# A change to a kernel

A Trainium2 kernel in Tile for eight cores. Each change is traced through the code before it is run; then its result is given, and at the end why.

## The inputs

From the reference program:

~~~python
kernel_name = 'mk_conv_attn_hybrid_d2_conv_nchw128_r4_6133c3'
~~~

The reference program's inputs, by name, type and shape, before any split over the cores:

~~~text
x: bfloat16 [16, 32, 56, 56]
L0_conv_w2: bfloat16 [32, 32, 1, 3]
L0_conv_p6w: bfloat16 [1, 32, 7, 1]
L0_conv_w7: bfloat16 [32, 1, 1, 5]
L0_conv_w8: bfloat16 [32, 1, 5, 5]
L0_conv_p9w: bfloat16 [1, 1, 7, 32]
L1_attn_Wq: bfloat16 [32, 32]
L1_attn_bq: bfloat16 [32]
L1_attn_Wk: bfloat16 [32, 32]
L1_attn_bk: bfloat16 [32]
L1_attn_Wv: bfloat16 [32, 32]
L1_attn_bv: bfloat16 [32]
L1_ffn_router_w: bfloat16 [32, 8]
L1_ffn_router_b: bfloat16 [8]
L1_ffn_expert_w: bfloat16 [8, 32, 32]
L1_ffn_expert_b: bfloat16 [8, 32]
~~~

## The kernel

This version passes the check below. Parts that the changes do not touch are left out, as marked.

~~~python
import ml_dtypes
import numpy as np
import concourse.bass as bass
import concourse.tile as tile
from concourse import mybir
AF = mybir.ActivationFunctionType
ALU = mybir.AluOpType
AX = mybir.AxisListType
BF = mybir.dt.bfloat16
F32 = mybir.dt.float32
I32 = mybir.dt.int32
C = 32
NB = 4
TB = 784
W = 56
R = 14
HALO = 4
PW = 68
XSW = 64
HC = 0.375
T2W = 60
NCH = 7
CN = [128] * 6 + [16]
NWARM = 40
TOP, BURST, KEEP = 850, 5000, 1600
GUARD = 4900.0
def input_shard_spec():
    return {"x": (("core_a", "core_b", "hbm"), None, None, None)}
def _consts():
# ... lines 30 to 58 left out
    for a in parts:
        offs.append((o, o + a.shape[1]))
        o += a.shape[1]
    return np.concatenate(parts, 1).astype(ml_dtypes.bfloat16), offs
def _sel():
    sel = np.zeros((32, 8, 128), np.float32)
    for q in range(4):
        for e in range(8):
            sel[8 * q + e, e, 32 * q:32 * q + 32] = 1.0
    return sel.astype(ml_dtypes.bfloat16)
def kernel(tc, ins, outs):
# ... lines 70 to 75 left out
    V, A, P_, PE, SY = nc.vector, nc.scalar, nc.gpsimd, nc.tensor, nc.sync
    from contextlib import ExitStack
    with ExitStack() as es:
# ... lines 79 to 83 left out
        psU = es.enter_context(tc.psum_pool(name="psU", bufs=1))
        psM = es.enter_context(tc.psum_pool(name="psM", bufs=1))
        def r4(ap, n=4):
            return ap.unsqueeze(1).to_broadcast([ap.shape[0], n, ap.shape[1]])
        def b3(ap):
            return ap.rearrange("p (b f) -> p b f", b=4)
        def bc(ap, n):
            return ap.unsqueeze(2).to_broadcast([ap.shape[0], ap.shape[1], n])
        def r3(ap, n=4):
            return ap.unsqueeze(2).to_broadcast([ap.shape[0], ap.shape[1], n, ap.shape[2]])
        xrs = [sp.tile([128, 22, W], BF, name=f"xr{s}") for s in range(2)]
        xws = [sp.tile([128, XSW, W], BF, name=f"xw{s}") for s in range(2)]
        XG = sp.tile([128, 22, PW], BF, name="XG")
        XS = sp.tile([128, XSW, XSW], BF, name="XS")
        T2 = sp.tile([128, 20, T2W], BF, name="T2")
        tb = sp.tile([128, 896], F32, name="tb")
        sqt = sp.tile([128, 28, 33], F32, name="sqt")
        def load_xr(s, engs):
            for b in (0, 1, 2, 3):
                r0, r1 = max(0, 14 * b - HALO), min(56, 14 * b + R + HALO)
                d0 = r0 - (14 * b - HALO)
                engs[b].dma_start(out=xrs[s][32 * b:32 * b + 32, d0:d0 + (r1 - r0), :], in_=x[s, :, r0:r1, :])
        def load_xw(s, engs):
            for q in range(4):
                v = q % 2
                engs[q].dma_start(out=xws[s][32 * q:32 * q + 32, 4 - 2 * v:60 - 2 * v, :], in_=x[s, :, :, :])
        one = cp.tile([128, 1], F32, name="one")
        V.memset(one[:], 1.0)
        junk = cp.tile([128, 1], F32, name="junk")
        A.activation(junk[:], one[:], AF.Exp)
        load_xr(0, [SY, SY, A, A])
        cst = cp.tile([128, cnp.shape[1]], BF, name="cst")
# ... lines 116 to 118 left out
        w2n = cp.tile([32, 32, 3], BF, name="w2n")
        A.dma_start(out=w2n[:], in_=ins["L0_conv_w2"].rearrange("o c h w -> o c (h w)"))
        wx = cp.tile([128, 7, 7], BF, name="wx")
        P_.memset(wx[:], 0.0)
        wdw = cp.tile([32, 12], BF, name="wdw")
        SY.dma_start(out=wdw[:, 0:5], in_=ins["L0_conv_w7"].rearrange("c o h w -> c (o h w)"))
        SY.dma_start(out=wdw[:, 5:12], in_=ins["L0_conv_p6w"].rearrange("o c k z -> (o c) (k z)"))
        p9 = cp.tile([128, 7, 32], BF, name="p9")
# ... lines 127 to 132 left out
        wqk = cp.tile([32, 64], BF, name="wqk")
        SY.dma_start(out=wqk[:, 0:32], in_=ins["L1_attn_Wq"][:, :])
        SY.dma_start(out=wqk[:, 32:64], in_=ins["L1_attn_Wk"][:, :])
        bqt = cp.tile([1, 32], BF, name="bqt")
        SY.dma_start(out=bqt[:], in_=ins["L1_attn_bq"][:].unsqueeze(0))
        wcat = cp.tile([32, 296], BF, name="wcat")
        bcat = cp.tile([1, 296], BF, name="bcat")
# ... lines 140 to 145 left out
        SEL = cp.tile([32, 8, 128], BF, name="SEL")
# ... lines 147 to 166 left out
        KT = [sp.tile([128, 896], BF, name=f"KT{s}") for s in range(2)]
        KT2 = [sp.tile([32, 2, 64], BF, name=f"KT2{s}") for s in range(2)]
        TTA = [sp.tile([128, 2, 32], BF, name=f"TTA{s}") for s in range(2)]
        TT = [sp.tile([128, 28, 32], BF, name=f"TT{s}") for s in range(2)]
        TR = [sp.tile([128, 28, 32], F32, name=f"TR{s}") for s in range(2)]
        TBB = [sp.tile([128, 896], BF, name=f"TBB{s}") for s in range(2)]
        tlo = sp.tile([128, 896], BF, name="tlo")
        QR = [sp.tile([128, 7, 512], BF, name=f"QR{s}") for s in range(2)]
        QM = [sp.tile([128, 4, 64], BF, name=f"QM{s}") for s in range(2)]
        UB = [sp.tile([128, 896], BF, name=f"UB{s}") for s in range(2)]
# ... lines 177 to 182 left out
        def rsqrt(v, n, pre):
            yi = wk.tile([128, n], I32, name=pre + "yi")
            V.tensor_scalar(yi[:], v.bitcast(I32), -0.5, 1597463007.0, op0=ALU.mult, op1=ALU.add)
            y = yi[:].bitcast(F32)
            a = wk.tile([128, n], F32, name=pre + "ra")
            V.tensor_tensor(a[:], y, y, op=ALU.mult)
            z = wk.tile([128, n], F32, name=pre + "rz")
            V.tensor_tensor(z[:], a[:], v, op=ALU.mult)
            w = wk.tile([128, n], F32, name=pre + "rw")
            V.scalar_tensor_tensor(w[:], z[:], -10.0 / 3.0, z[:], op0=ALU.add, op1=ALU.mult)
            o = wk.tile([128, n], F32, name=pre + "ro")
            V.scalar_tensor_tensor(o[:], w[:], 5.0, y, op0=ALU.add, op1=ALU.mult)
            return o[:]
        class Banks:
            def __init__(self, fast):
                self.fast, self.k, self.t, self.pre = fast, 0, None, []
            def get(self):
                if self.pre:
                    return self.pre.pop(0)
                k = self.k % self.fast if self.fast else 6
                self.k += 1
                if k in (0, 3):
                    self.t = psS.tile([128, 3, 512], F32, name="S3")
                if k < 6:
                    return self.t[:, k % 3, :]
                m = psM.tile([128, 512], F32, name="M")
                return m[:]
        Kc = {}
        load = [0]
        Kc["W2"] = cp.tile([128, 3, 128], BF, name="W2")
        V.memset(Kc["W2"][:], 0.0)
        wz = cp.tile([128, 512], BF, name="wz")
        V.memset(wz[:], 0.0)
        wps = psM.tile([128, 512], F32, name="M")
# ... lines 217 to 219 left out
        def prep_a(bk):
            Kc["CMf"] = CMf = cp.tile([128, 128], F32, name="CMf")
            V.tensor_copy(CMf[:], CM)
        def prep_b(bk):
            w2r = cp.tile([32, 3, 4, 32], BF, name="w2r")
            V.tensor_copy(w2r[:], r3(w2n[:].rearrange("o c j -> o j c")))
            b = bk.get()
            for j in range(3):
                PE.matmul(b[:, 32 * j:32 * j + 32], w2r[:, j, :, :].rearrange("p a b -> p (a b)"), ID[0:32, 0:32],
                          start=True, stop=True)
            W2 = Kc["W2"]
            for q in range(4):
                A.copy(W2[32 * q:32 * q + 32, :, 32 * q:32 * q + 32], b[32 * q:32 * q + 32, 0:96].rearrange("p (j o) -> p j o", j=3))
        def prep_c(bk):
            Kc["IDF"] = IDF = cp.tile([128, 128], F32, name="IDF")
# ... lines 235 to 237 left out
            Kc["wd4"] = wd4 = cp.tile([128, 12], F32, name="wd4")
            V.tensor_copy(wd4[:], b[:, 0:12])
            Kc["W8"] = W8 = cp.tile([128, 9, 32], BF, name="W8")
# ... lines 241 to 243 left out
            Kc["W7"] = W7 = cp.tile([128, 5, 128], BF, name="W7")
            P_.tensor_tensor(W7[:], r4(ID, 5), bc(wd4[:, 0:5], 128), op=ALU.mult)
            sc = -1.0 / (np.sqrt(3136.0) * np.sqrt(224.0))
            pm = cp.tile([128, 7, 32], F32, name="pm")
            V.scalar_tensor_tensor(pm[:], p9[:], float(sc), bc(wd4[:, 5:12], 32), op0=ALU.mult, op1=ALU.mult)
            Kc["PM"] = PM = cp.tile([128, 7, 4, 32], F32, name="PM")
# ... lines 250 to 252 left out
            Kc["CTF"] = CTF = cp.tile([128, 128], F32, name="CTF")
            V.tensor_copy(CTF[:], CTR)
        def prep_d():
            tl = psS.tile([128, 3, 512], F32, name="S3")
            t2 = tl[:, 2, :]
            b0 = tl[:, 0, :]
            PE.matmul(b0[:, 0:296], D4[0:32, :], wcat[:], start=True, stop=False)
            PE.matmul(b0[:, 0:296], E0[0:1, :], bcat[:], start=False, stop=True)
            b1 = tl[:, 1, :]
            PE.matmul(b1[0:32, 0:32], wqk[:, 0:32], DI[0:32, 0:32], start=True, stop=False)
            PE.matmul(b1[0:32, 0:32], bqt[:], E0[0:1, 0:32], start=False, stop=True)
            PE.matmul(b1[0:32, 32:64], wqk[:, 0:32], DI[0:32, 32:64], start=True, stop=True)
            PE.matmul(b1[0:32, 64:128], wqk[:, 32:64], DI[0:32, :], start=True, stop=True)
            qkT = cp.tile([32, 128], F32, name="qkT")
            V.tensor_copy(qkT[:], b1[0:32, 0:128])
            qT4 = cp.tile([32, 128], F32, name="qT4")
            V.tensor_copy(b3(qT4[:]), r4(qkT[:, 0:32]))
            b = t2[:, 0:128]
            PE.matmul(b[:, 0:128], qT4[:], r4(qkT[:, 64:96]), start=True, stop=True)
            Gf = cp.tile([128, 128], F32, name="Gf")
            V.scalar_tensor_tensor(Gf[:], b[:, 0:128], float(1 / np.sqrt(32.0)), GM, op0=ALU.mult, op1=ALU.mult)
            Kc["bmf"] = bmf = cp.tile([128, 4], F32, name="bmf")
            V.tensor_copy(bmf[:], b3(BM)[:, :, 0])
            Kc["GB"] = GB = cp.tile([128, 4, 128], BF, name="GB")
            P_.tensor_tensor(GB[:], r4(Gf[:]), bc(bmf[:], 128), op=ALU.mult)
            qs = cp.tile([32, 33], F32, name="qs")
            V.tensor_scalar(qs[:, 0:32], qkT[:, 32:64], 8.0, None, op0=ALU.mult)
            V.tensor_scalar(qs[:, 32:33], qkT[:, 0:1], float(np.sqrt(2.0)), None, op0=ALU.mult)
            b = t2[:, 128:512]
            PE.matmul(b[0:33, 0:32], qs[:], qkT[:, 96:128], start=True, stop=True)
            bs = cp.tile([33, 32], F32, name="bs")
            V.tensor_copy(bs[:], b[0:33, 0:32])
            V.tensor_tensor(bs[:], bs[:], bs[:], op=ALU.mult)
            PE.matmul(b[0:1, 64:96], Kc["CTF1"][0:33, :], bs[:], start=True, stop=True)
            bsum = cp.tile([1, 2], F32, name="bsum")
            V.tensor_reduce(bsum[:, 0:1], b[0:1, 64:96], axis=AX.X, op=ALU.add)
            flag = cp.tile([1, 1], I32, name="flag")
            V.tensor_scalar(flag[:], bsum[:, 0:1], GUARD, None, op0=ALU.is_gt)
            Kc["flag"] = flag
            wv = cp.tile([128, 32], F32, name="wv")
            rm = cp.tile([128, 1], F32, name="rm")
            V.tensor_reduce(rm[:], b0[:, 0:32], axis=AX.X, op=ALU.add)
            V.tensor_scalar(rm[:], rm[:], 1.0 / 32, None, op0=ALU.mult)
            V.tensor_scalar(wv[:], b0[:, 0:32], rm[:], None, op0=ALU.subtract)
            Kc["Wv"] = Wv = cp.tile([128, 4, 34], BF, name="Wv")
            V.tensor_tensor(Wv[:, :, 0:32], r4(wv[:]), b3(BM), op=ALU.mult)
            V.tensor_copy(Wv[:, :, 32], DEN)
            V.tensor_scalar(Wv[:, :, 33], bmf[:], rm[:], None, op0=ALU.mult)
            Kc["Wr"] = Wr = cp.tile([128, 4, 8], F32, name="Wr")
            wrt = cp.tile([128, 8], F32, name="wrt")
            V.tensor_tensor(wrt[:], b0[:, 32:40], TIE, op=ALU.add)
            V.tensor_tensor(Wr[:], r4(wrt[:]), b3(BM)[:, :, 0:8], op=ALU.mult)
            Kc["Wh"] = Wh = cp.tile([128, 32], BF, name="Wh")
            P_.tensor_copy(Wh[:], Wr[:].rearrange("p a b -> p (a b)"))
            Kc["Wl"] = Wl = cp.tile([128, 32], BF, name="Wl")
            P_.tensor_tensor(Wl[:], Wr[:].rearrange("p a b -> p (a b)"), Wh[:], op=ALU.subtract)
            Kc["WE"] = WE = cp.tile([128, 8, 128], BF, name="WE")
            wec = cp.tile([128, 256], BF, name="wec")
            A.copy(wec[:], b0[:, 40:296])
            P_.tensor_tensor(WE[:].rearrange("p e (a b) -> p e a b", a=4), r3(wec[:].rearrange("p (e c) -> p e c", e=8)),
                             b3(BM).unsqueeze(1).to_broadcast([128, 8, 4, 32]), op=ALU.mult)
        Kc["CTF1"] = one
        ready = set()
        def prologue(s, safe=False):
            first = s == 0 and not safe
            w7 = first
            xr, xw = xrs[s], xws[s]
            if not first and not safe:
                load_xr(s, [SY] * 4)
                load_xw(s, [SY] * 4)
                yield "d", 6
            bk = Banks(7 if first else 0)
            def cpy(o, i, act):
                if first and act:
                    A.copy(o, i)
                else:
                    V.tensor_copy(o, i)
            st = wk.tile([128, 2, 6], F32, name="st")
# ... lines 331 to 333 left out
            mv = wk.tile([128, 2], F32, name="mv")
            V.bn_aggr(mv[:], st[:].rearrange("p a b -> p (a b)"))
            V.scalar_tensor_tensor(mv[:, 1:2], mv[:, 0:1], mv[:, 0:1], mv[:, 1:2], op0=ALU.mult, op1=ALU.add)
            if first:
                prep_a(bk)
            else:
# ... lines 340 to 342 left out
            me = wk.tile([128, 2], F32, name="me")
            V.tensor_copy(me[:], b[:, 0:2])
            nv = wk.tile([128, 1], F32, name="nv")
            V.scalar_tensor_tensor(nv[:], me[:, 0:1], me[:, 0:1], me[:, 1:2], op0=ALU.mult, op1=ALU.subtract)
            vv = wk.tile([128, 1], F32, name="vv")
            V.tensor_scalar(vv[:], nv[:], -1.0, 1e-5, op0=ALU.mult, op1=ALU.add)
            rq = rsqrt(vv[:], 1, "gn")
            rs = wk.tile([128, 1], F32, name="rs")
            V.tensor_scalar(rs[:], rq, HC, None, op0=ALU.mult)
            nb = wk.tile([128, 1], F32, name="nb")
# ... lines 353 to 356 left out
            xg = XG
            if first:
                prep_b(bk)
            W2 = Kc["W2"]
            yield "p", 3
            def stacked(h):
                o, i = XS[64 * h:64 * h + 64, 2:60, 4 - 2 * h:60 - 2 * h], xw[64 * h:64 * h + 64, 2:60, :]
                V.tensor_scalar(o, i, rs[64 * h:64 * h + 64], nb[64 * h:64 * h + 64], op0=ALU.mult, op1=ALU.add)
                P_.memset(XS[64 * h:64 * h + 32, 2:4, :], 0.0)
                P_.memset(XS[64 * h + 32:64 * h + 64, 58:60, :], 0.0)
            GT = wk.tile([124, 7, 4, 128], BF, name="GT")
            xgf = xg[:].rearrange("p r w -> p (r w)")
            for r0 in (0, 2, 4, 6):
# ... lines 370 to 377 left out
                cpy(GT[:, r0:r0 + nr, :, :].rearrange("p r g m -> p (r g m)"), b[0:124, 0:nr * 512], r0 in (2, 6))
                if r0 == 0 and first:
                    prep_c(bk)
                if r0 in (2, 4) and not first:
                    stacked(r0 // 2 - 1)
                load[0] = 512 * nr
                yield "p", 1
            for i, (q0, q1) in enumerate(((0, 7), (7, 14), (14, 20))):
                b = bk.get()
                n = (q1 - q0) * W
                for j in range(3):
                    PE.matmul(b[:, 0:n], W2[:, j, :], xg[:, 1 + q0:1 + q1, 3 + j:3 + j + W], start=j == 0, stop=j == 2)
                (A.copy if first else V.tensor_copy)(T2[:, q0:q1, 2:2 + W], b[:, 0:n].rearrange("p (r w) -> p r w", w=W))
                load[0] = 1176
                yield ("p", 1) if i < 2 else ("P", 1)
            if first:
                stacked(0)
                stacked(1)
            acc = wk.tile([128, 784], F32, name="acc")
            a3 = acc[:].rearrange("p (r w) -> p r w", w=W)
            def side(i):
                for kx in ((0, 1), (2, 3), (4,))[i]:
                    V.scalar_tensor_tensor(a3, T2[:, 3:17, kx:kx + W], Kc["wd4"][:, kx:kx + 1],
                                           xr[:, HALO:HALO + R, :] if kx == 0 else a3, op0=ALU.mult, op1=ALU.add)
            b = bk.get()
            k = 0
            for r in range(7):
                for q in range(4):
                    for z in range(4):
                        PE.matmul(b[32 * z:32 * z + 32, 0:128], GT[:, r, 3, 32 * q:32 * q + 32], GT[:, r, :, 32 * q:32 * q + 32],
                                  start=k == 0, stop=k == 27)
                    k += 1
                if r % 2:
                    if not first:
                        side(r // 2)
                    load[0] = 1024
                    yield ("h", 1) if r == 5 else ("H", 1)
            GG = wk.tile([128, 7, 32], F32, name="GG")
            V.tensor_copy(GG[:, 0:4, :].rearrange("p g a -> p (g a)"), b[:, 0:128])
            V.transpose(GG[:, 4:7, :].rearrange("p g a -> p (g a)"), GG[:, 0:3, :].rearrange("p g a -> p (g a)"))
            W10 = wk.tile([128, 7, 128], BF, name="W10")
            for m0, m1 in ((0, 4), (4, 7)):
                V.tensor_tensor(W10[:, m0:m1].rearrange("p k (a b) -> p k a b", a=4), r3(GG[:, m0:m1, :]), Kc["PM"][:, m0:m1], op=ALU.mult)
            if first:
                prep_d()
                X = psS.tile([128, 3, 512], F32, name="S3")
                Y = psU.tile([128, 512], F32, name="U")
                bk.pre = [X[:, 0, :], X[:, 1, :], X[:, 2, :], Y[:]]
            load[0] = 512
            yield "P", 2
            cens, ys = [None, None], [None, None]
            GS = ((0, 3), (3, 7))
            kf = float(HC * np.sqrt(32.0))
            def conv_t2(h):
                o = oo[h]
                if w7:
                    for kx in range(5):
                        PE.matmul(o, Kc["W7"][:, kx, :], T2[:, 3 + 7 * h:10 + 7 * h, kx:kx + W], start=False, stop=False,
                                  skip_group_check=True)
                        if kx == 2:
                            load[0] = 1176
                            yield "H", 1
                for m in range(7):
                    ky = m if m < 4 else 10 - m
                    PE.matmul(o, W10[:, m, :], T2[:, ky + 7 * h:ky + 7 * h + 7, 2:2 + W], start=False, stop=m == 6,
                              skip_group_check=True)
                    if m == 2 and (not w7 or first):
                        load[0] = 1176
                        yield "h", 1
                    if w7 and not first and m in (0, 3):
                        load[0] = 1176
                        yield ("H" if m == 0 else "h"), 1
                load[0] = 1176
                tbh, TBh = tb[:, 392 * h:392 * h + 392], TBB[s][:, 392 * h:392 * h + 392]
                if w7:
                    V.tensor_tensor(tbh.rearrange("p (r w) -> p r w", w=W), o.rearrange("p (r w) -> p r w", w=W),
                                    xr[:, HALO + 7 * h:HALO + 7 * h + 7, :], op=ALU.add)
                else:
                    V.tensor_tensor(tbh, o, acc[:, 392 * h:392 * h + 392], op=ALU.add)
                P_.tensor_copy(TBh, tbh)
                f0 = 384 if first else 0
                P_.tensor_tensor(tlo[:, 392 * h + f0:392 * h + 392], tbh[:, f0:], TBh[:, f0:], op=ALU.subtract)
                yield ("P" if h == 0 and not first else "p"), 1
            oo = []
            def conv_t8(h):
                o = bk.get()[:, 0:392]
                oo.append(o)
                for k in range(9):
                    for q in range(4):
                        PE.matmul(o[32 * q:32 * q + 32], Kc["W8"][:, k, :],
                                  XS[:, 14 * q + 7 * h + 4 * (k // 3):14 * q + 7 * h + 4 * (k // 3) + 7, 4 * (k % 3):4 * (k % 3) + W],
                                  start=k == 0, stop=False, skip_group_check=True)
                    if k % 3 == 2:
                        load[0] = 1176
                        yield "H", 1
            yield from conv_t8(0)
            if not first:
                yield from conv_t2(0)
                yield from conv_t8(1)
                yield from conv_t2(1)
            def ln_a(gi):
                c0, c1 = GS[gi]
                nt = c1 - c0
                ng = 4 * nt
                b = bk.get()
                load[0] = 256 * nt
                for c in range(c0, c1):
                    bb = b[:, 128 * (c - c0):128 * (c - c0) + 128]
                    if first:
                        PE.matmul(bb, tb[:, 128 * c:128 * c + 128], Kc["CTF"][:, 0:128], start=True, stop=True)
                    else:
                        PE.matmul(bb, TBB[s][:, 128 * c:128 * c + 128], CTR, start=True, stop=False)
                        PE.matmul(bb, tlo[:, 128 * c:128 * c + 128], CTR, start=False, stop=True)
                cen = b[:, 0:128 * nt].rearrange("p (g c) -> p g c", c=32)
                sg = sqt[:, 4 * c0:4 * c1, :]
                if first:
                    A.activation(sg[:, :, 0:32], cen, AF.Square)
                else:
                    V.tensor_copy(TR[s][:, 4 * c0:4 * c1, :], cen)
                    cen = TR[s][:, 4 * c0:4 * c1, :]
                    P_.tensor_tensor(sg[:, :, 0:32], cen, cen, op=ALU.mult)
                cens[gi] = cen
                yield ("p", 1) if gi == 0 else ("d", 2)
            def ln_b(gi):
                c0, c1 = GS[gi]
                ng = 4 * (c1 - c0)
                var = wk.tile([128, ng], F32, name=f"var{gi}")
                V.tensor_reduce(var[:], sqt[:, 4 * c0:4 * c1, :], axis=AX.X, op=ALU.add)
                ys[gi] = y = rsqrt(var[:], ng, f"l{gi}")
                V.scalar_tensor_tensor(TT[s][:, 4 * c0:4 * c1, 1:32], cens[gi][:, :, 1:32], kf, bc(y, 31), op0=ALU.mult, op1=ALU.mult)
                yield "p", 1
            def ln_c(gi):
                c0, c1 = GS[gi]
                bT = bk.get().bitcast(BF)
                tt2 = TT[s][:].rearrange("p g c -> p (g c)")
                for c in range(c0, c1):
                    PE.transpose(bT[:, 128 * (c - c0):128 * (c - c0) + 128], tt2[:, 128 * c:128 * c + 128], ID)
                cpy(KT[s][:, 128 * c0:128 * c1], bT[:, 0:128 * (c1 - c0)], True)
                load[0] = 512
                yield "p", 1
            def ln_d(gi):
                c0, c1 = GS[gi]
                ng = 4 * (c1 - c0)
                ff = wk.tile([128, ng], F32, name=f"ff{gi}")
                V.tensor_scalar(ff[:], ys[gi], kf, 1.0, op0=ALU.mult, op1=ALU.add)
                V.tensor_tensor(TR[s][:, 4 * c0:4 * c1, :], cens[gi], bc(ff[:], 32), op=ALU.mult)
                yield "p", 1
            def query(c):
                b = bk.get()
                n = CN[c]
                for q in range(4):
                    PE.matmul(b[:, q * n:(q + 1) * n], Kc["GB"][:, q, :], KT[s][:, 128 * c:128 * c + n], start=True, stop=True)
                cpy(QR[s][:, c, 0:4 * n], b[:, 0:4 * n], c % 2 == 0)
                ready.add((s, "q", c))
                load[0] = 4 * n
                yield "p", 1
            def d(g):
                for _, w in g:
                    yield "d", w
            if first:
                yield from conv_t2(0)
                yield from ln_a(0)
                yield from ln_b(0)
                yield from ln_c(0)
                yield from query(0)
                bk = Banks(0)
                yield from d(ln_d(0))
                first = False
                yield "split", 0
                yield "p", 1
                yield from query(1)
                yield from conv_t8(1)
                yield from conv_t2(1)
                yield from query(2)
                yield from ln_a(1)
                yield from ln_b(1)
                yield from ln_c(1)
            else:
                yield "p", 2
                yield from ln_a(0)
                yield from ln_a(1)
                yield from d(ln_b(0))
                yield from ln_b(1)
                yield from ln_c(0)
                yield from ln_c(1)
                for c in (0, 1, 2):
                    yield from query(c)
                yield from d(ln_d(0))
            ready.add((s, "k1"))
            for q in range(4):
                V.tensor_copy(KT2[s][:, :, 16 * q:16 * q + 16], r4(KT[s][32 * q:32 * q + 32, 768:784], 2))
            yield from ln_d(1)
            b = bk.get().bitcast(BF)
            PE.transpose(b[:, 0:32], KT2[s][:].rearrange("p a b -> p (a b)"), ID[0:32, 0:32])
            V.tensor_copy(TTA[s][0:64, 0, :], b[0:64, 0:32])
            V.tensor_copy(TTA[s][64:128, 1, :], b[64:128, 0:32])
            ready.add((s, "t"))
            yield "p", 1
            for c in range(3, 7):
                yield from query(c)
            if safe:
                guard(s)
            V.tensor_tensor(QM[s][:], r4(QR[s][:, 6, 0:64]), bc(Kc["bmf"][:], 64), op=ALU.mult)
            ready.add((s, "m"))
            yield "d", 1
        def guard(s):
            bk = Banks(0)
            for c in range(7):
                n = CN[c]
                mx = wk.tile([128, 4, 8], F32, name="mx")
                for b in range(4):
                    for kq in range(4):
                        for hh, (k0, k1) in enumerate(((0, 512), (512, 784))):
                            t = bk.get()
                            PE.matmul(t[0:n, 0:k1 - k0], QR[s][32 * kq:32 * kq + 32, c, b * n:(b + 1) * n],
                                      KT[s][32 * kq:32 * kq + 32, k0:k1], start=True, stop=True)
                            V.tensor_reduce(mx[0:n, b, 2 * kq + hh:2 * kq + hh + 1], t[0:n, 0:k1 - k0], axis=AX.X, op=ALU.max)
                m4 = wk.tile([128, 4], F32, name="m4")
                V.tensor_reduce(m4[0:n], mx[0:n], axis=AX.X, op=ALU.max)
                ml = wk.tile([128, 4, 128], BF, name="ml")
                V.tensor_tensor(ml[0:n], r4(E0[0:n, :]), bc(m4[0:n], 128), op=ALU.mult)
                t = bk.get()
                for b in range(4):
                    PE.matmul(t[:, b * n:(b + 1) * n], ml[0:n, b, :], ID[0:n, 0:n], start=True, stop=True)
                V.tensor_tensor(QR[s][:, c, 0:4 * n], QR[s][:, c, 0:4 * n], t[:, 0:4 * n], op=ALU.subtract)
        class Fill:
            def __init__(self):
                self.q = []
            def add(self, g, wait=1):
                self.q.append([g, "p", wait])
            def step(self, out=False):
                load[0] = 0
                pe = False
                act = self.q[0:4]
                for st in act:
                    st[2] = max(0, st[2] - 1)
                held = any(st[1] in "hH" for st in act)
                for st in act:
                    if st[1] == "end" or st[2] > 0 or (out and st[1] not in "PH"):
                        continue
                    if st[1] in "pPhH":
                        if pe or (st[1] in "pP" and held):
                            continue
                        pe = True
                    try:
                        st[1], st[2] = next(st[0])
                    except StopIteration:
                        st[1] = "end"
                    held = held or st[1] in "hH"
                self.q = [st for st in self.q if st[1] != "end"]
            def drain(self):
                while self.q:
                    self.step()
        class Attention:
            def __init__(self, fill):
                self.fill, self.units, self.U, self.open, self.cnt = fill, [], {}, set(), {}
            def add(self, s, hooks):
                def ks(c):
                    return [("k", c, kt) for kt in range(24)]
                def t(c):
                    return [("t", c, None)]
                def pairs(bl):
                    return [dict(s=s, bl=bl[i:i + 3], hooks=hooks) for i in range(0, len(bl), 3)]
                k0, k1, k2, k3, k5 = [ks(c) for c in (0, 1, 2, 3, 5)]
                bl = k0[:12] + k1[:12] + k2[:12] + k3[:12] + k0[12:] + t(0) + k1[12:] + k2[12:] + t(1) + k3[12:] + t(2) + ks(4)
                us = pairs(bl) + [dict(s=s, six=0, hooks=hooks), dict(s=s, six=1, hooks=hooks)] + pairs(k5)
                us[0]["first"] = True
                for u in us:
                    u["needs"] = nd = set()
                    if "six" in u:
                        nd |= {(s, "m"), (s, "k1"), (s, "t")}
                    for ty, c, kt in u.get("bl", []):
                        nd |= {(s, "t"), (s, "q", 2 * c), (s, "q", 2 * c + 1)} if ty == "t" else {(s, "q", c)} | ({(s, "k1")} if kt >= 12 else set())
                cnt = {}
                for u in us:
                    u["out"] = u.get("six") == 1
                    for ty, c, kt in u.get("bl", []):
                        for cc in ((2 * c, 2 * c + 1) if ty == "t" else (c,)):
                            cnt[cc] = cnt.get(cc, 0) + 1
                            u["out"] = u["out"] or cnt[cc] == 25
                for i in range(0, len(us), 12):
                    for u in us[i:i + 3]:
                        u["renew"] = True
                self.units += us
            def qk(self, u):
                s = u["s"]
                u["S"] = S = psS.tile([128, 3, 512], F32, name="S3")
                if self.fill is not None and self.fill.q:
                    n = BURST if u is self.units[0] else (KEEP if u.get("renew") else TOP) - load[0]
                    while n >= 64:
                        k = min(n, 512)
                        PE.matmul(S[:, 0, 0:k], wz[:, 0:128], wz[:, 0:k], start=True, stop=True)
                        n -= k
                if "six" not in u:
                    for j, (ty, c, kt) in enumerate(u["bl"]):
                        if ty == "t":
                            for z in range(2):
                                PE.matmul(S[64 * z:64 * z + 64, j, :], KT2[s][:, z, :], QR[s][0:32, 2 * c + z, :], start=True, stop=True)
                        else:
                            i, q = kt // 4, kt % 4
                            PE.matmul(S[:, j, :], KT[s][32 * q:32 * q + 32, 128 * i:128 * i + 128], QR[s][32 * q:32 * q + 32, c, :],
                                      start=True, stop=True)
# ... lines 680 to 685 left out
            def act(self, u):
                u["P"] = Pt = pp.tile([128, 3, 512], BF, name="P3")
                S = u.pop("S")
                if "six" not in u:
                    m = len(u["bl"])
                    A.activation(Pt[:, 0:m], S[:, 0:m], AF.Exp)
                elif u["six"] == 0:
                    A.activation(Pt[:], S[:], AF.Exp)
                else:
                    A.activation(Pt[0:64, 0, 0:64], S[0:64, 0, 0:64], AF.Exp)
            def pv(self, u):
                s, Pt = u["s"], u["P"]
                if "first" in u:
                    self.U[s] = psU.tile([128, 512], F32, name="U")
                def mm(lhsT, mov, c, n, start, last):
                    U = self.U[s]
                    for q in range(4):
                        PE.matmul(U[32 * q:32 * q + 32, c % 4 * 128:c % 4 * 128 + n], lhsT, mov(q),
                                  start=start, stop=last, skip_group_check=True)
                done = []
                if "six" not in u:
                    for j, (ty, c, kt) in enumerate(u["bl"]):
                        mov = lambda q: Pt[:, j, 128 * q:128 * q + 128]
                        if ty == "t":
# ... lines 710 to 712 left out
                        for cc, lhsT in parts:
                            grp = (s, cc // 4)
                            st = grp not in self.open
                            self.open.add(grp)
                            self.cnt[s, cc] = self.cnt.get((s, cc), 0) + 1
                            full = self.cnt[s, cc] == 25
                            mm(lhsT, mov, cc, 128, st, full)
                            if full:
                                V.tensor_copy(UB[s][:, 128 * cc:128 * (cc + 1)], self.U[s][:, 128 * (cc % 4):128 * (cc % 4 + 1)])
                                done.append(cc)
                elif u["six"] == 0:
                    for kt in range(24):
# ... lines 725 to 727 left out
                else:
                    mm(TTA[s][0:64, 0, :], lambda q: Pt[0:64, 0, 16 * q:16 * q + 16], 6, 16, False, True)
                    V.tensor_copy(UB[s][:, 768:784], self.U[s][:, 256:272])
                    done.append(6)
                for c in done:
                    if c in u["hooks"]:
                        u["hooks"][c]()
            def run(self):
                us, n = self.units, len(self.units)
                def qk(u):
                    while self.fill is not None and not u["needs"] <= ready:
                        self.fill.step()
                    self.qk(u)
                for u in us[0:2]:
                    qk(u)
                    self.act(u)
                for i, u in enumerate(us):
                    nx = us[i + 2] if i + 2 < n else None
                    if nx is not None:
                        qk(nx)
                    self.pv(u)
                    if self.fill is not None:
                        self.fill.step(i + 1 < n and us[i + 1]["out"])
                    if nx is not None:
                        self.act(nx)
        gdr = [nc.dram_tensor(f"gates{i}", [32, 384], BF) for i in range(3)]
        fn = [0]
        def route(lg, ng):
            m1 = wk.tile([128, 12], F32, name="m1", bufs=3)[:, 0:ng]
            V.tensor_reduce(m1, lg, axis=AX.X, op=ALU.max)
            d1 = wk.tile([128, 12, 8], F32, name="d1", bufs=3)[:, 0:ng]
            V.tensor_tensor(d1, lg, bc(m1, 8), op=ALU.subtract)
            d2 = wk.tile([128, 12, 8], F32, name="d2", bufs=3)[:, 0:ng]
            V.tensor_scalar(d2, d1, 0.0, -1e30, op0=ALU.is_ge, op1=ALU.mult)
            V.tensor_tensor(d2, d2, d1, op=ALU.add)
            m2 = wk.tile([128, 12], F32, name="m2", bufs=3)[:, 0:ng]
            V.tensor_reduce(m2, d2, axis=AX.X, op=ALU.max)
            V.tensor_tensor(d2, d1, bc(m2, 8), op=ALU.is_ge)
            yield "d", 1
            ee = wk.tile([128, 12, 8], F32, name="ee", bufs=3)[:, 0:ng]
            A.activation(ee, d1, AF.Exp)
            yield "d", 2
            V.tensor_tensor(ee, ee, d2, op=ALU.mult)
            sm = wk.tile([128, 12], F32, name="sm", bufs=3)[:, 0:ng]
            V.tensor_reduce(sm, ee, axis=AX.X, op=ALU.add)
            V.reciprocal(sm, sm)
            gt = wk.tile([128, 12, 8], BF, name="gt", bufs=3)[:, 0:ng]
            V.tensor_tensor(gt, ee, bc(sm, 8), op=ALU.mult)
            return gt.rearrange("p g e -> p (g e)")
        def ffn_hidden(s, c0, c1, ob, dq):
            k2 = fn[0] % 3
            fn[0] += 1
            nt = c1 - c0
# ... lines 781 to 790 left out
            rd = wk.tile([128, 12], F32, name="rd", bufs=3)[:, 0:ng]
            V.reciprocal(rd, bv[:, :, 32])
            cen = wk.tile([128, 12, 32], F32, name="hcen", bufs=3)[:, 0:ng]
            V.tensor_tensor(cen, bv[:, :, 0:32], bc(rd, 32), op=ALU.mult)
            mn = wk.tile([128, 12], F32, name="mn", bufs=3)[:, 0:ng]
            V.tensor_tensor(mn, bv[:, :, 33], rd, op=ALU.mult)
            P_.tensor_tensor(cen, cen, TR[s][:, 4 * c0:4 * c1, :], op=ALU.add)
            sg = fsq[k2][:, 0:ng, :]
            P_.tensor_tensor(sg[:, :, 0:32], cen, cen, op=ALU.mult)
            TNb = wk.tile([128, 12, 32], BF, name="hTN", bufs=3)[:, 0:ng]
            P_.tensor_tensor(TNb, cen, bc(mn, 32), op=ALU.add)
            yield "d", 2
            var = wk.tile([128, 12], F32, name="hvar", bufs=3)[:, 0:ng]
            V.tensor_reduce(var, sg, axis=AX.X, op=ALU.add)
            y = rsqrt(var, ng, f"h{nt}")
            UF = wk.tile([128, 12, 32], F32, name="UF", bufs=3)[:, 0:ng]
            V.scalar_tensor_tensor(UF, cen, float(HC * np.sqrt(32.0)), bc(y, 32), op0=ALU.mult, op1=ALU.mult)
            uh, ul = UH[k2][:, 0:ng, :], UL[k2][:, 0:ng, :]
            P_.tensor_copy(uh[:, :, 1:32], UF[:, :, 1:32])
            P_.tensor_tensor(ul[:, :, 1:32], UF[:, :, 1:32], uh[:, :, 1:32], op=ALU.subtract)
            yield "p", 3
            b = bk.get().bitcast(BF)
            for i, u in enumerate((uh, ul)):
                u2 = u.rearrange("p g c -> p (g c)")
                for d in range(nt):
                    PE.transpose(b[:, 128 * (nt * i + d):128 * (nt * i + d) + 128], u2[:, 128 * d:128 * d + 128], ID)
            UT2 = wk.tile([128, 768], BF, name="UT2", bufs=3)
            V.tensor_copy(UT2[:, 0:256 * nt], b[:, 0:256 * nt])
            load[0] = 256 * nt
            yield "p", 1
            b = bk.get()
            for d in range(nt):
                h_, l_ = UT2[:, 128 * d:128 * d + 128], UT2[:, 128 * (nt + d):128 * (nt + d) + 128]
                PE.matmul(b[:, 32 * d:32 * d + 32], h_, Wh[:], start=True, stop=False)
                PE.matmul(b[:, 32 * d:32 * d + 32], h_, Wl[:], start=False, stop=False)
                PE.matmul(b[:, 32 * d:32 * d + 32], l_, Wh[:], start=False, stop=True)
            lgs = wk.tile([128, 12, 8], F32, name="lgs", bufs=3)[:, 0:ng]
            V.tensor_copy(lgs.rearrange("p g e -> p (g e)"), b[:, 0:32 * nt])
            gt2 = yield from route(lgs, ng)
            yield "p", 1
            b = bk.get().bitcast(BF)
            for d in range(nt):
                PE.transpose(b[0:32, 128 * d:128 * d + 128], gt2[:, 32 * d:32 * d + 32], ID)
            gT = wk.tile([32, 384], BF, name="gT", bufs=3)
            V.tensor_copy(gT[:, 0:128 * nt], b[0:32, 0:128 * nt])
            gd = gdr[k2]
            dq.dma_start(out=gd[:, 0:128 * nt], in_=gT[:, 0:128 * nt])
            Z = wk.tile([128, 8, 384], BF, name="Zh", bufs=2)
            for q in range(4):
                dq.dma_start(out=Z[32 * q:32 * q + 32, :, 0:nn],
                             in_=gd[8 * q:8 * q + 8, 0:nn].unsqueeze(0).to_broadcast([32, 8, nn]))
            yield "d", 6
            for h in range(2):
                V.tensor_tensor(Z[:, 4 * h:4 * h + 4, 0:nn], Z[:, 4 * h:4 * h + 4, 0:nn], r4(UT2[:, 0:nn]), op=ALU.mult)
                yield ("d", 1) if h == 0 else ("P" if nt > 1 else "p", 2)
            b = bk.get()
            bo = b[:, 0:nn]
            PE.matmul(bo, AVG, TBB[s][:, 128 * c0:128 * c0 + nn], start=True, stop=False)
            for d in range(nt):
                n = CN[c0 + d]
                PE.matmul(b[:, 128 * d:128 * d + n], TNb[0:n, 4 * d:4 * d + 4, :].rearrange("p q c -> p (q c)"), ID[0:n, 0:n],
                          start=False, stop=False)
            for e in range(8):
                if nt > 1 and e in (1, 4):
                    load[0] = 3 * nn
                    yield ("H", 1) if e == 1 else ("h", 1)
                PE.matmul(bo, WE[:, e, :], Z[:, e, 0:nn], start=False, stop=e == 7)
            load[0] = 1200
            V.tensor_copy(ob, b[:, 0:nn])
            yield "d", 1
        def ffn(s, c0, c1, ob, tail=False):
            bk = Banks(6 if tail else 0)
            nt = c1 - c0
            ng = 4 * nt
            pre = "f"
            Wv, Wr, WE, IDF = Kc["Wv"], Kc["Wr"], Kc["WE"], Kc["IDF"]
            def wt(shape, dt, nm):
                t = wk.tile([128] + [4 * a if i == 0 else a for i, a in enumerate(shape)], dt, name="f" + nm)
                return t[:, 0:ng]
# ... lines 870 to 876 left out
            rd = wk.tile([128, ng], F32, name=f"rd{nt}", bufs=2)
# ... lines 878 to 880 left out
            mn = wk.tile([128, ng], F32, name=f"mn{nt}", bufs=2)
# ... lines 882 to 884 left out
            var = wk.tile([128, ng], F32, name=f"fvar{nt}", bufs=2)
# ... lines 886 to 889 left out
            UT = FU[:, 0:ng, :]
# ... lines 891 to 893 left out
            UTF = wk.tile([128, 128], F32, name="UTF")
            UTT = wk.tile([128, 128], BF, name="UTT")
# ... lines 896 to 914 left out
            gT = wk.tile([32, 128], BF, name="gTt")
# ... lines 916 to 918 left out
            for d in range(nt):
                n = CN[c0 + d]
                Z = wk.tile([128, 8, 128], BF, name="Z", bufs=2)
# ... lines 922 to 927 left out
                    yield "d", 1
                b = bk.get()
                PE.matmul(b[:, 0:n], TNb[0:n, 4 * d:4 * d + 4, :].rearrange("p q c -> p (q c)"), ID[0:n, 0:n], start=True, stop=False)
                PE.matmul(b[:, 0:n], AVG, TBB[s][:, 128 * (c0 + d):128 * (c0 + d) + n], start=False, stop=False)
                for e in range(8):
                    PE.matmul(b[:, 0:n], WE[:, e, :], Z[:, e, 0:n], start=False, stop=e == 7)
                V.tensor_copy(ob[:, col:col + n], b[:, 0:n])
                col += n
                yield "d", 1
        outv = out.rearrange("(r s) c h w -> s r c (h w)", s=2)
        def store(s, rb, t0, n, eng):
            for q in range(4):
                dst = outv[s, :, :, TB * q + t0:TB * q + t0 + n].rearrange("r c t -> c r t")
                eng.dma_start(out=dst, in_=rb[32 * q:32 * q + 32, :, :])
        fsq = [sp.tile([128, 12, 33], F32, name=f"fsq{i}") for i in range(3)]
        FU = sp.tile([128, 4, 32], F32, name="FU")
        UH = [sp.tile([128, 12, 32], BF, name=f"UH{i}") for i in range(3)]
        UL = [sp.tile([128, 12, 32], BF, name=f"UL{i}") for i in range(3)]
        for i in range(3):
            P_.memset(fsq[i][:, :, 32], 32e-5)
            P_.memset(UH[i][:, :, 0], 1.0)
            P_.memset(UL[i][:, :, 0], 0.0)
        P_.memset(FU[:, :, 0], 1.0)
        obs = {"0a": sp.tile([128, 384], BF, name="ob0a"), "0b": sp.tile([128, 400], BF, name="ob0b"),
               "1a": sp.tile([128, 384], BF, name="ob1a"), "1b": sp.tile([128, 256], BF, name="ob1b"),
               "1c": sp.tile([128, 144], BF, name="ob1c")}
        def job(s, c0, c1, nm, o0, tail=False, q=None):
            n = sum(CN[c0:c1])
            if tail:
                yield from ffn(s, c0, c1, obs[nm][:, o0:o0 + n], tail)
            else:
                yield from ffn_hidden(s, c0, c1, obs[nm][:, o0:o0 + n], q or SY)
        pro0 = prologue(0)
        while next(pro0)[0] != "split":
            pass
        fill = Fill()
        pro1 = prologue(1)
        fill.add(pro0)
        fill.add(pro1)
        rbs = {nm: sp.tile([128, 8, obs[nm].shape[1]], BF, name="rb" + nm) for nm in obs}
        with tc.collective(replica_groups=[list(range(8))], shared_outs=[rbs[nm][:] for nm in obs], sems=len(obs)) as cc:
            recv = dict(zip(obs, cc.sems))
            def post(nm):
                cc.remote_dma_broadcast_einops(rbs[nm][:], obs[nm][:], remote_sem=recv[nm], repeat="R p f -> S p R f")
            def last(nm):
                yield "d", 3
                post(nm)
                yield "d", 1
            def seq(*gs):
                for g in gs:
                    yield from g
            at = Attention(fill)
            at.add(0, {2: lambda: fill.add(seq(job(0, 0, 3, "0a", 0), last("0a"))), 6: lambda: fill.add(job(0, 6, 7, "0b", 384)),
                       5: lambda: fill.add(seq(job(0, 3, 6, "0b", 0), last("0b")))})
            at.add(1, {2: lambda: fill.add(seq(job(1, 0, 3, "1a", 0), last("1a"))), 3: lambda: fill.add(job(1, 3, 4, "1b", 0)),
                       4: lambda: fill.add(seq(job(1, 4, 5, "1b", 128), last("1b"))), 6: lambda: fill.add(job(1, 6, 7, "1c", 128))})
            with tc.manual_schedule(engines={mybir.EngineType.PE, mybir.EngineType.Activation, mybir.EngineType.DVE, mybir.EngineType.Pool}):
                at.run()
            with tc.high_priority(offset=2000):
                for _ in job(1, 5, 6, "1c", 0, True):
                    pass
            fill.drain()
            post("1c")
            for nm in obs:
                cc.wait_inc(recv[nm], 16, acquire=[rbs[nm][:]])
        for nm, (s, t0, n) in {"0a": (0, 0, 384), "0b": (0, 384, 400), "1a": (1, 0, 384), "1b": (1, 384, 256), "1c": (1, 640, 144)}.items():
            store(s, rbs[nm], t0, n, SY)
        flag = nc.values_load(Kc["flag"][0:1, 0:1], engines=[mybir.EngineType.PE, mybir.EngineType.DVE, mybir.EngineType.Activation,
                                                            mybir.EngineType.Pool],
                              min_val=0, max_val=1, skip_runtime_bounds_check_because="is_gt gives 0 or 1")
        with tc.If(flag > 0, preferred_fallthrough_block=False):
            for s in range(2):
                load_xr(s, [P_] * 4)
                load_xw(s, [P_] * 4)
                for _ in prologue(s, True):
# ... lines 1003 to 1010 left out
                for c0, c1, nm, o0, fin in jobs:
                    for _ in job(s, c0, c1, nm, o0, q=P_):
                        pass
                    if fin is not None:
                        rb = rbs[nm]
                        with tc.collective(replica_groups=[list(range(8))], shared_outs=[rb[:]], sems=1) as cc:
# ... lines 1017 to 1020 left out
~~~

## The check

Each version is built for the chip and then run in the instruction-level simulator with its race detector on. The run must end, and the outputs must be finite and agree with the reference within bounds. A version can fail by a data race, a semaphore race, a deadlock, NaN or inf, wrong values, a read of memory that it has not written, or a refusal by the build. The simulator fills memory that was never written with NaN and refuses most reads of bytes that still belong to an earlier tile. Tile gives a tile its slot at its first write; tiles of one tag take their slots in the order in which the code first writes them, while other ready work may be reordered; a deadlock over slots is found when the kernel is built.

## Change 1, to the kernel above

~~~diff
--- before.py
+++ after.py
@@ -422,7 +422,8 @@
                 prep_d()
                 X = psS.tile([128, 3, 512], F32, name="S3")
                 Y = psU.tile([128, 512], F32, name="U")
-                bk.pre = [X[:, 0, :], X[:, 1, :], X[:, 2, :], Y[:]]
+                Mt = psM.tile([128, 512], F32, name="M")
+                bk.pre = [X[:, 0, :], X[:, 1, :], Mt[:], X[:, 2, :], Y[:], X[:, 0, :]]
             load[0] = 512
             yield "P", 2
             cens, ys = [None, None], [None, None]
@@ -457,7 +458,7 @@
                 P_.tensor_copy(TBh, tbh)
                 f0 = 384 if first else 0
                 P_.tensor_tensor(tlo[:, 392 * h + f0:392 * h + 392], tbh[:, f0:], TBh[:, f0:], op=ALU.subtract)
-                yield ("P" if h == 0 and not first else "p"), 1
+                yield "p", 1
             oo = []
             def conv_t8(h):
                 o = bk.get()[:, 0:392]
@@ -471,10 +472,6 @@
                         load[0] = 1176
                         yield "H", 1
             yield from conv_t8(0)
-            if not first:
-                yield from conv_t2(0)
-                yield from conv_t8(1)
-                yield from conv_t2(1)
             def ln_a(gi):
                 c0, c1 = GS[gi]
                 nt = c1 - c0
@@ -497,7 +494,7 @@
                     cen = TR[s][:, 4 * c0:4 * c1, :]
                     P_.tensor_tensor(sg[:, :, 0:32], cen, cen, op=ALU.mult)
                 cens[gi] = cen
-                yield ("p", 1) if gi == 0 else ("d", 2)
+                yield ("d", 2) if gi == 0 or w7 else ("p", 1)
             def ln_b(gi):
                 c0, c1 = GS[gi]
                 ng = 4 * (c1 - c0)
@@ -537,32 +534,40 @@
             if first:
                 yield from conv_t2(0)
                 yield from ln_a(0)
+                yield from conv_t8(1)
                 yield from ln_b(0)
                 yield from ln_c(0)
                 yield from query(0)
+                yield from query(1)
                 bk = Banks(0)
                 yield from d(ln_d(0))
                 first = False
                 yield "split", 0
-                yield "p", 1
-                yield from query(1)
-                yield from conv_t8(1)
+                yield "H", 1
                 yield from conv_t2(1)
                 yield from query(2)
+                yield from query(3)
                 yield from ln_a(1)
                 yield from ln_b(1)
                 yield from ln_c(1)
+                more = range(4, 7)
             else:
-                yield "p", 2
+                yield from conv_t2(0)
                 yield from ln_a(0)
+                for _ in ln_b(0):
+                    yield "P", 1
+                yield from conv_t8(1)
+                yield from conv_t2(1)
+                yield from ln_c(0)
+                yield from query(0)
                 yield from ln_a(1)
-                yield from d(ln_b(0))
+                yield from query(1)
                 yield from ln_b(1)
-                yield from ln_c(0)
+                yield from query(2)
+                yield from query(3)
                 yield from ln_c(1)
-                for c in (0, 1, 2):
-                    yield from query(c)
                 yield from d(ln_d(0))
+                more = range(4, 7)
             ready.add((s, "k1"))
             for q in range(4):
                 V.tensor_copy(KT2[s][:, :, 16 * q:16 * q + 16], r4(KT[s][32 * q:32 * q + 32, 768:784], 2))
@@ -573,7 +578,7 @@
             V.tensor_copy(TTA[s][64:128, 1, :], b[64:128, 0:32])
             ready.add((s, "t"))
             yield "p", 1
-            for c in range(3, 7):
+            for c in more:
                 yield from query(c)
             if safe:
                 guard(s)
@@ -827,7 +832,7 @@
             lgs = wk.tile([128, 12, 8], F32, name="lgs", bufs=3)[:, 0:ng]
             V.tensor_copy(lgs.rearrange("p g e -> p (g e)"), b[:, 0:32 * nt])
             gt2 = yield from route(lgs, ng)
-            yield "p", 1
+            yield "p", 2
             b = bk.get().bitcast(BF)
             for d in range(nt):
                 PE.transpose(b[0:32, 128 * d:128 * d + 128], gt2[:, 32 * d:32 * d + 32], ID)
@@ -962,7 +967,7 @@
             pass
         fill = Fill()
         pro1 = prologue(1)
-        fill.add(pro0)
+        fill.q.append([pro0, "H", 1])
         fill.add(pro1)
         rbs = {nm: sp.tile([128, 8, obs[nm].shape[1]], BF, name="rb" + nm) for nm in obs}
         with tc.collective(replica_groups=[list(range(8))], shared_outs=[rbs[nm][:] for nm in obs], sems=len(obs)) as cc:
~~~

### Trace

1. Hunks, in order.
 - `bk.pre`: a new `Mt` of tag "M" in `psM`, and six entries X0, X1, Mt, X2, Y, X0 in place of four.
 - `conv_t2`: the last yield is always "p".
 - After `conv_t8(0)`: the `not first` block goes.
 - `ln_a`: the yield is "d",2 for gi 0 or for `w7`, otherwise "p",1.
 - Order of the prologue in both arms: `conv_t8(1)`, `query` and `ln_*` move; `query(3)` is added before `ln_c(1)`; `more = range(4, 7)`. Touches tb, TBB, tlo, sqt, KT, QR, and the tag "M".
 - The last query loop uses `more`.
 - `ffn_hidden`: "p",2 after `route`.
 - `fill.q.append([pro0, "H", 1])`: pro0 enters the fill as a holder.

2. Does each get of the first prologue meet a fitting bank? After `prep_d` the calls run: `conv_t8(0)` takes X0, `ln_a(0)` X1, `conv_t8(1)` Mt, `ln_c(0)` X2, `query(0)` Y, `query(1)` X0. That is six gets for six entries. X0's second use comes after `V.tensor_tensor(tbh..., o...)` of h = 0 has read its first contents, and Tile tracks that read before the PE write. X1 holds `cens[0]`, read by `ln_b(0)` and `ln_d(0)`, both before "split"; nothing else is given X1. All outputs are at most 512 fp32 columns: 392, 384, 392, 384 bf16 columns, 512, 512. The Trainium skill (PSUM) bounds a matmul output by one bank, and each fits.

3. Can `Mt`, open across "split", lock the "M" slot? `conv_t8(1)` opens accumulation in Mt with `stop=False`; `conv_t2(1)` closes it after the split. The visible attention units take `psS` "S3" and `psU` "U", not "M". In `Fill`, pro0 enters as "H", so `held` is true and pro1, in "p", is skipped by `st[1] in "pP" and held`. First step: pro0 runs kx 0..2 and yields "H". Second: kx 3..4 and m = 0, yields "H". Third: m = 1..3, yields "h". Fourth: m = 4..6, the add that reads Mt, then "p". In that fourth step `pe` is already true, so pro1 is skipped again. Only from the fifth step can `bk.get()` of either stream write a new "M" tile, and by then Mt's reader is in the code. The slot order is sound.

4. Do X and Y delay the attention units into a cycle? Y's last reader is the copy in `query(0)`, X's last are the `query(1)` copy and `ln_d(0)`; all precede "split", and the units' S3 and U tiles follow. No cycle appears there.

5. Removed block: `conv_t2(0)`, `conv_t8(1)`, `conv_t2(1)` for the second prologue. They come back in the `else` arm: `conv_t2(0)` runs at once after `conv_t8(0)`, then `ln_a(0)`, the wrapped `ln_b(0)`, `conv_t8(1)`, `conv_t2(1)`. `ln_a(0)` reads TBB and tlo columns 0..383, all written by h = 0, which covers 0..391. `ln_a(1)` reads from 384 on, after h = 1. For s = 0, h = 0 writes tlo 384..391 through `f0 = 384`, and h = 1 runs after `first = False`, so `f0 = 0` writes 392..783. The padding above 784 is set, if anywhere, in lines left out. The operands this reorder moves have writers earlier in the code.

6. Holding in the second prologue: `conv_t8` and the interior of `conv_t2` yield "H" or "h", so no other "p" stream takes "M" while the accumulator is open. `ln_a(0)` now yields "d",2, but what follows is `ln_b`, with Vector work only, before the next PE state "P". `ln_a(1)` of pro0 yields "d" and is followed by `ln_b(1)`, again Vector only. In `ln_a` with `first` false, the centred values go to `TR[s]`, so "M" is not kept. The yields hold together.

7. Which KT bytes does each query read, and who wrote them? `query(c)` has `KT[s][:, 128 * c:128 * c + n]`, with `CN[3] = 128`. Writers visible: `ln_c(gi)`, `cpy(KT[s][:, 128 * c0:128 * c1], ...)` with `GS = ((0, 3), (3, 7))`. So `ln_c(0)` writes columns 0..383 and `ln_c(1)` 384..895.
 - c = 0 reads 0..127: written.
 - c = 1 reads 128..255, c = 2 reads 256..383: written.
 - c = 3 reads 384..511: a column range of `ln_c(1)` only.

8. Where does `query(3)` stand? In pro0: `query(2)`, `query(3)`, `ln_a(1)`, `ln_b(1)`, `ln_c(1)`. In the other arm: `query(2)`, `query(3)`, `ln_c(1)`. In both, the read of KT columns 384..511 precedes the only printed write of them. Before the change, chunk 3 was in `range(3, 7)`, after `ln_c(1)` in either arm, and now `more` starts at 4, so it is not computed again. No reorder can rescue this: Tile follows program order for the dependency, so the later write waits on the read, not the reverse.

9. Might something else fill those columns? `KT` has one tile per s, made with its own name in `sp`, and no printed line but `ln_c` writes it. Lines 177 to 182, after its creation, are left out and could hold a memset; what they hold is not guessed. The padding columns 784..895 of KT come from `ln_c(1)` as well, so the printed code gives KT no need of one. The tile already has its slot through `ln_c(0)`, so the build has no unwritten-tile cause to stop; the simulator meets bytes that were never written, NaN by its fill.

10. What follows: `PE.matmul(... KT[s][:, 384:512] ...)` takes the bytes as moving operand, the result goes to `QR[0][:, 3, 0:512]`, and `ready.add((s, "q", 3))` admits the k3 units. Exp and PV would carry NaN into the U accumulator. The same holds for s = 1.

11. Remaining places. `ffn_hidden`'s "p",2 only delays by a step and touches no buffer order. `more` covers chunks 4, 5, 6, all after `ln_c(1)`. The needs of the k3 units are satisfied earlier, so `run` cannot hang on them.

12. Weighing: PSUM slots and holding close by steps 2 to 6. The certain fault, on every schedule, is `query(3)` reading KT columns 384..511 before `ln_c(1)` has written them. It should be met first as a read of never-written memory in the query matmul of chunk 3 of s = 0; a report as NaN on the way is the nearest alternative, and wrong values would need an unseen memset.

Verdict before the run: it reads memory that it has not written, or goes out of bounds (chance of passing: 4 in 100).

### Result

The version read memory that it had not written, or went out of bounds.

~~~text
concourse.bass_interp.WorkerFailure: Worker process crashed during simulation: 1 (exit code 1), 2 (exit code 1), 3 (exit code 1), 4 (exit code 1), 5 (exit code 1), 6 (exit code 1), 7 (exit code 1), 8 (exit code 1)
Worker 1 raised RuntimeError: Attempt to read data for sbuf tensor KT0_191 (id: 27) accessed memory that's uninitialized
(The other workers' errors are in this exception's `raised`, and on stderr.)
~~~

## Trying a fix

Steps 7 and 8 found this fault: the message's sbuf tensor `KT0_191` is `KT[0]`, whose columns 384..511 `query(3)` reads before `ln_c(1)`. Both arms need `query(3)` behind `ln_c(1)`; placing it directly there keeps chunk 3 ahead of `ready.add((s, "k1"))`, as the change intended.

~~~diff
--- before.py
+++ after.py
@@ -547,8 +547,8 @@
                 yield from conv_t2(1)
                 yield from query(2)
-                yield from query(3)
                 yield from ln_a(1)
                 yield from ln_b(1)
                 yield from ln_c(1)
+                yield from query(3)
                 more = range(4, 7)
             else:
@@ -565,6 +565,6 @@
                 yield from ln_b(1)
                 yield from query(2)
+                yield from ln_c(1)
                 yield from query(3)
-                yield from ln_c(1)
                 yield from d(ln_d(0))
                 more = range(4, 7)
~~~

`ln_c(1)` writes KT columns 384..895 of either s before `query(3)` reads 384..511, and `more` still covers chunks 4 to 6 once each. The bank list is untouched, since both moves lie after "split" or in the other arm. The k3 units become ready later, so the fill steps shift. The remaining risk is a slot cycle among the overlapping `ffn_hidden` jobs, whose `Z` has two buffers, which the first crash would have hidden; it looks small. Chance of passing: 80 in 100.

The patched version passed the check.

The pass confirms the cure: in both arms `query(3)` now follows its writer. It gives up only computing chunk 3 ahead of `ln_c(1)`; the rest of change 1 stays, though no hunk was tested alone, and nothing was run on a chip. One phrase of the forecast is false, "which the first crash would have hidden": slot deadlocks are found at build, and that crash came "during simulation". No other printed place needs mending.

## Why change 1 failed

The deciding rule is that a read needs a write earlier in the code: Tile takes dependencies in code order, so a later write waits for the read and cannot feed it. That `query(3)` stands ahead of `ln_c(1)` comes from the code, and that a read of memory not yet written fails comes from the check's description. Before the change, `for c in range(3, 7)` behind `ln_c(1)` protected chunk 3. By the code a chip would be harmed (not run): stale SBUF bytes would enter `QR[s][:, 3, ...]` and the chunk 3 scores.

The trace in hindsight. Steps 7 and 8 decided it and hold. Step 3 is false in its count of the steps: the first `next` on pro0 after "split" only reaches `yield "H", 1`, so kx 0 to 2 run in the second step, kx 3 and 4 with m = 0 in the third, m = 1 to 3 in the fourth, and m = 4 to 6 with the add that reads Mt in the fifth. Another "M" write can therefore come only from the sixth step, and the conclusion of step 3 stands, since pro1 is skipped in all five. Step 11 overstates that the "p", 2 "touches no buffer order": with one more step of waiting, another stream can call `bk.get()` first, so the order of the writes of tag "M" can change; the fault does not turn on it. Step 9 left open what lines 177 to 182 hold; the message settles that they do not fill the columns read in `KT[0]`. The patched version keeps the six-entry `bk.pre`, the "H" start of pro0 and the other moves, and its pass supports step 2, the conclusion of step 3, and step 6 in the simulator only.

To carry over. When a change moves a chunked read such as `query(c)` ahead of a writer of the tile that it reads, work out each chunk's column range and check that a writer of that range precedes it in every arm.
